# A change to a kernel

A Trainium2 kernel in Tile. Each change is traced through the code before it is run; then its result is given, and at the end why.

## The inputs

The reference program's inputs, by name, type and shape:

~~~text
x: float32 [16, 1024, 256]
adj: float32 [16, 1024, 1024]
L0_gnn_W_w: float32 [256, 256]
L0_gnn_W_b: float32 [256]
L0_gnn_a_w: float32 [512]
L0_gnn_a_b: float32 [1]
L1_gnn_weight: float32 [256, 256]
L1_gnn_bias: float32 [256]
L2_gnn_W_ioux: float32 [512, 256]
L2_gnn_b_ioux: float32 [512]
L2_gnn_W_iouh: float32 [512, 256]
L2_gnn_b_iouh: float32 [512]
L2_gnn_W_coux: float32 [256, 256]
L2_gnn_b_coux: float32 [256]
L2_gnn_W_couh: float32 [256, 256]
L2_gnn_b_couh: float32 [256]
L3_gnn_epsilon: float32 []
L3_gnn_W1: float32 [256, 1024]
L3_gnn_b1: float32 [1024]
L3_gnn_rms_weight: float32 [1024]
L3_gnn_W2: float32 [1024, 256]
L3_gnn_b2: float32 [256]
~~~

## The kernel

This version passes the check below. Parts that the changes do not touch are left out, as marked.

~~~python
from collections import deque
from contextlib import ExitStack
import concourse.bass as bass
import concourse.tile as tile
from concourse import mybir
from concourse.masks import make_identity
from concourse._compat import with_exitstack
F32 = mybir.dt.float32
AF = mybir.ActivationFunctionType
ALU = mybir.AluOpType
AX = mybir.AxisListType
PSUM = bass.MemoryType.PSUM
DRAM = bass.MemoryType.DRAM
P = 128
B, N, D, H = 16, 1024, 256, 1024
NT = N // P
DC = D // P
HC = H // P
S = 16
NS = P // S
G2 = 2
GB = B // G2
GR = GB * S
KS = (1, 1, 2, 2, 2, 2, 2, 5)
BASES = (1, 1, 2, 2, 2, 2, 2, 4)
LN_EPS = 1e-5
RMS_EPS = 1e-6
DEG_EPS = 1e-5
def bcast_row(ap, n):
    return bass.AP(tensor=ap.tensor, offset=ap.offset, ap=[[0, P], [1, n]])
@with_exitstack
def gnn_stack(ctx: ExitStack, tc: tile.TileContext, a: dict, out: bass.AP):
    nc = tc.nc
    const = ctx.enter_context(tc.tile_pool(name="const", bufs=1))
    dram = ctx.enter_context(tc.tile_pool(name="dram", bufs=1, space=DRAM))
    ident = const.tile([P, P], F32, name="ident")
    make_identity(nc, ident)
    ones = const.tile([P, P], F32, name="ones")
    nc.vector.memset(ones, 1.0)
    mhalf = const.tile([P, 1], F32, name="mhalf")
    nc.vector.memset(mhalf, -0.5)
    x2_d = dram.tile([B, N, D], F32, name="x2_d")
    he_d = dram.tile([B, N, D], F32, name="he_d")
    heT_d = dram.tile([B, P, DC, N], F32, name="heT_d")
    hn_d = dram.tile([B, N, D], F32, name="hn_d")
    hs_d = [[dram.tile([GB * P, D], F32, name=f"hs{t}_{g}_d") for g in range(G2)] for t in range(NT)]
    near_d = dram.tile([NT * B * P, P + S], F32, name="near_d")
    next_d = dram.tile([B, NT - 1, P, P - S], F32, name="next_d")
    order_d = dram.tile([2, NT, NS, B, S], mybir.dt.int32, name="order_d")
    step = const.tile([P, P], F32, name="step")
    nc.gpsimd.iota(step, pattern=[[1, P]], base=0, channel_multiplier=0, allow_small_or_imprecise_dtypes=True)
    place = const.tile([P, NT * B], F32, name="place")
    dinv = const.tile([P, B, NT], F32, name="dinv")
    def rows(ap):
        return ap.rearrange("(t p) d -> p t d", p=P)
    def inv_sqrt(pool, src, eps, shape, name, mul=1.0):
        t = pool.tile(shape, F32, name=name + "_v")
        if mul == 1.0:
            nc.vector.tensor_scalar(t, src, eps, None, op0=ALU.add)
        else:
            nc.vector.tensor_scalar(t, src, mul, eps, op0=ALU.mult, op1=ALU.add)
        r = pool.tile(shape, F32, name=name)
        nc.gpsimd.tensor_tensor(r, t, mhalf.to_broadcast(shape), ALU.pow)
        return r
    def ln_relu(small, big, x):
        mv = small.tile([P, NT, 2], F32, name="mv")
        for t in range(NT):
            st = small.tile([P, 6], F32, name="st", bufs=4)
            nc.vector.bn_stats(st, x[:, t])
            nc.vector.bn_aggr(mv[:, t], st)
        rs = inv_sqrt(small, mv[:, :, 1], LN_EPS, [P, NT], "rs")
        h = big.tile([P, NT, D], F32, name="h", bufs=2)
        for t in range(NT):
            nc.vector.tensor_scalar(h[:, t], x[:, t], mv[:, t, 0:1], rs[:, t : t + 1],
                                    op0=ALU.subtract, op1=ALU.mult)
            nc.scalar.activation(h[:, t], h[:, t], AF.Relu)
        return h
    base_d = dram.tile([B, P, DC, P], F32, name="base_d")
    more = [const.tile([1, N // S], mybir.dt.int32, name=f"more{k}") for k in range(2)]
    def orders(pool, psum):
        def piece(j0):
            nz = pool.tile([P, S, P], F32, name="ad")
            for t in range(NT):
                nc.sync.dma_start(nz[t * B : (t + 1) * B], a["adj"][:, t * P + j0 : t * P + j0 + S, t * P : (t + 1) * P])
            nc.vector.tensor_scalar(nz[:, :, j0:], nz[:, :, j0:], 0.0, 2.0, op0=ALU.not_equal, op1=ALU.mult)
            return nz
        def tile_(name, n=P):
            return pool.tile([P, n], F32, name="o_" + name)
        chain = tile_("chain")
        nc.vector.memset(chain, 1.0)
        for j0 in range(0, P, S):
            nz = piece(j0)
            for j in range(j0, min(j0 + S, P - 1)):
                nc.vector.scalar_tensor_tensor(chain[:, j + 1 :], nz[:, j - j0, j + 1 :], chain[:, j : j + 1],
                                               chain[:, j + 1 :], op0=ALU.mult, op1=ALU.max)
            yield
        key = tile_("key")
        nc.vector.tensor_scalar(key, step, 1 / 256, 1.0, op0=ALU.mult, op1=ALU.add)
        nc.vector.tensor_mul(key, key, chain)
        junk = tile_("junk")
        pos = tile_("pos")
        for i in range(P):
            nc.vector.scalar_tensor_tensor(junk, key, key[:, i : i + 1], ones, op0=ALU.is_lt, op1=ALU.mult,
                                           accum_out=pos[:, i : i + 1])
            if i % 32 == 31:
                yield
        pt = psum.tile([P, 512], F32, name="pt")
        nc.tensor.transpose(pt[:, :P], pos, ident)
        nc.vector.tensor_copy(place, pt[:, :P])
        yield
        node = tile_("key")
        for p in range(P):
            nc.vector.scalar_tensor_tensor(junk, pos, float(p), step, op0=ALU.is_equal, op1=ALU.mult,
                                           accum_out=node[:, p : p + 1])
            if p % 32 == 31:
                yield
        first = tile_("first", 2)
        nc.gpsimd.iota(first[:, :1], pattern=[[0, 1]], base=0, channel_multiplier=P, allow_small_or_imprecise_dtypes=True)
        of8 = tile_("of8", GB)
        nc.vector.tensor_reduce(of8, ident.rearrange("p (q r) -> p r q", r=GB), AX.X, ALU.add)
        nc.vector.scalar_tensor_tensor(junk[:, :GB], step[:, :GB], float(P), of8, op0=ALU.mult, op1=ALU.mult,
                                       accum_out=first[:, 1:])
        for k in range(2):
            table = pool.tile([P, P], mybir.dt.int32, name="o_table")
            nc.vector.tensor_scalar(junk, node, first[:, k : k + 1], None, op0=ALU.add)
            nc.vector.tensor_copy(table, junk)
            for t in range(NT):
                nc.sync.dma_start(order_d[k, t].rearrange("s b i -> b s i"),
                                  table[t * B : (t + 1) * B].rearrange("b (s i) -> b s i", i=S))
        yield
        sub = tile_("sub")
        nc.vector.memset(sub, 0.0)
        for s in range(1, NS):
            nc.vector.scalar_tensor_tensor(sub, pos, float(s * S), sub, op0=ALU.is_ge, op1=ALU.add)
        nc.vector.memset(chain, 1.0)
        for j0 in range(0, P, S):
            nz = piece(j0)
            for j in range(j0, min(j0 + S, P - 1)):
                row = nz[:, j - j0, j + 1 :]
                nc.vector.scalar_tensor_tensor(row, sub[:, j + 1 :], sub[:, j : j + 1], row, op0=ALU.is_equal, op1=ALU.mult)
                nc.vector.scalar_tensor_tensor(chain[:, j + 1 :], row, chain[:, j : j + 1], chain[:, j + 1 :],
                                               op0=ALU.mult, op1=ALU.max)
            yield
        top = tile_("top", NS)
        for s in range(NS):
            nc.vector.scalar_tensor_tensor(junk, sub, float(s), chain, op0=ALU.is_equal, op1=ALU.mult)
            nc.vector.tensor_reduce(top[:, s : s + 1], junk, AX.X, ALU.max)
        most = pool.tile([1, NS, NT], F32, name="o_most")
        for s0 in range(0, NS, 4):
            pt = psum.tile([P, 512], F32, name="pt")
            for s in range(4):
                nc.tensor.transpose(pt[:1, s * P : (s + 1) * P], top[:, s0 + s : s0 + s + 1], ident)
            nc.vector.tensor_reduce(most[:, s0 : s0 + 4].rearrange("o s t -> o (s t)"),
                                    pt[:1].rearrange("o (q b) -> o q b", b=B), AX.X, ALU.max)
        need = pool.tile([1, NS, NT], F32, name="o_need")
        nc.vector.memset(need, 1.0)
        for k in range(1, S):
            nc.vector.scalar_tensor_tensor(need, most, 2.0 ** k, need, op0=ALU.is_ge, op1=ALU.add)
        for k in range(2):
            left = pool.tile([1, NT, NS], F32, name="o_left")
            for s in range(NS):
                nc.vector.tensor_scalar(left[:, :, s], need[:, s], float(KS[s] + k), 0.0, op0=ALU.subtract, op1=ALU.max)
            nc.vector.tensor_copy(more[k], left.rearrange("o t s -> o (t s)"))
        yield
    def layers_0_1():
        with ExitStack() as st:
            wp = st.enter_context(tc.tile_pool(name="w01", bufs=1))
            big = st.enter_context(tc.tile_pool(name="big01", bufs=1))
            small = st.enter_context(tc.tile_pool(name="small01", bufs=2))
            psum = st.enter_context(tc.tile_pool(name="psum01", bufs=2, space=PSUM))
            w0 = wp.tile([P, DC, D], F32, name="w0")
            nc.sync.dma_start(w0, a["W_wT"].rearrange("(c p) e -> p c e", p=P))
            w1 = wp.tile([P, DC, D], F32, name="w1")
            nc.sync.dma_start(w1, a["weight"].rearrange("(c p) e -> p c e", p=P))
            vec = {}
            for name, n in (("W_b", D), ("bias", D)):
                vec[name] = wp.tile([P, n], F32, name=name + "_sb")
                nc.sync.dma_start(vec[name], bcast_row(a[name], n))
            we = big.tile([P, DC, D + 1], F32, name="ad")
            nc.sync.dma_start(we[:, :, :D], a["W_w"].rearrange("(c p) d -> p c d", p=P))
            a2 = wp.tile([P, DC], F32, name="a2")
            with nc.allow_non_contiguous_dma(reason="two vectors, once"):
                nc.sync.dma_start(we[:, :, D], a["W_b"].rearrange("(c p) -> p c", p=P))
                nc.sync.dma_start(a2, a["a_w"][D:].rearrange("(c p) -> p c", p=P))
            pv = psum.tile([P, D + 1], F32, name="pmm")
            for c in range(DC):
                nc.tensor.matmul(pv, a2[:, c : c + 1].to_broadcast([P, P]), we[:, c], start=c == 0, stop=c == DC - 1)
            v = wp.tile([P, D + 1], F32, name="v")
            nc.vector.tensor_copy(v, pv)
            gs = [wp.tile([P, NT, 32], F32, name=f"gs{i}") for i in range(2)]
            for g in gs:
                nc.vector.memset(g, 0.0)
                nc.vector.memset(g[:, :, 1:2], 1.0)
            sel = wp.tile([P, 2], F32, name="sel")
            nc.vector.tensor_reduce(sel, ident.rearrange("p (q r) -> p r q", r=32)[:, :2], AX.X, ALU.add)
            def stats(x):
                mv = small.tile([P, NT, 2], F32, name="mv")
                for t in range(NT):
                    s6 = small.tile([P, 6], F32, name="s6", bufs=4)
                    nc.vector.bn_stats(s6, x[:, t])
                    nc.vector.bn_aggr(mv[:, t], s6)
                rs = inv_sqrt(small, mv[:, :, 1], LN_EPS, [P, NT], "rs")
                return mv, rs
            def normed(x, scale, mv, name, bufs):
                shift = small.tile([P, NT], F32, name="shift")
                nc.vector.scalar_tensor_tensor(shift, mv[:, :, 0], -1.0, scale, op0=ALU.mult, op1=ALU.mult)
                h = big.tile([P, NT, D], F32, name=name, bufs=bufs)
                for t in range(NT):
                    nc.scalar.activation(h[:, t], x[:, t], AF.Relu, bias=shift[:, t : t + 1], scale=scale[:, t : t + 1])
                return h
            def sums(at, h, ag):
                def part(n0, c):
                    pa = psum.tile([P, 512], F32, name="pa")
                    for mt in range(NT):
                        nc.tensor.matmul(pa, h[:, mt, c * P : (c + 1) * P], at[n0 // 512][:, mt],
                                         start=mt == 0, stop=mt == NT - 1)
                    if c == 0:
                        nc.scalar.copy(ag[:, c, n0 : n0 + 512], pa)
                    else:
                        nc.vector.tensor_copy(ag[:, c, n0 : n0 + 512], pa)
                return [lambda n0=n0, c=c: part(n0, c) for n0 in (0, 512) for c in range(DC)]
            at, x, q, g, h1, h2, dis = {}, {}, {}, {}, {}, {}, {}
            def load(b):
                x[b] = big.tile([P, NT, D], F32, name="x", bufs=3)
                nc.sync.dma_start(x[b], rows(a["x"][b]))
                at[b] = []
                load_half(b)
            def load_half(b):
                n0 = 512 * len(at[b])
                half = big.tile([P, NT, 512], F32, name="at", bufs=5)
                for t in range(0, NT, 4):
                    nc.sync.dma_start(half[:, t : t + 4], rows(a["adjT"][b])[:, t : t + 4, n0 : n0 + 512])
                at[b].append(half)
            def prepare(b):
                mv, rs = stats(x[b])
                yield
                q[b] = big.tile([P, NT, D], F32, name="q")
                f = small.tile([P, NT], F32, name="f")
                for t in range(NT):
                    nc.vector.tensor_scalar(q[b][:, t], x[b][:, t], mv[:, t, 0:1], 0.0, op0=ALU.subtract, op1=ALU.max)
                    junk = small.tile([P, D], F32, name="junk", bufs=1)
                    nc.vector.scalar_tensor_tensor(junk, q[b][:, t], rs[:, t : t + 1], v[:, :D],
                                                   op0=ALU.mult, op1=ALU.mult, accum_out=f[:, t : t + 1])
                    nc.gpsimd.tensor_tensor(x[b][:, t], x[b][:, t], vec["W_b"], ALU.add)
                g[b] = gs[b % 2]
                nc.scalar.activation(g[b][:, :, 0], f, AF.Exp, bias=v[:, D : D + 1])
                yield
                rg = small.tile([P, NT], F32, name="rg")
                nc.vector.tensor_mul(rg, rs, g[b][:, :, 0])
                for t in range(NT):
                    nc.scalar.activation(q[b][:, t], q[b][:, t], AF.Copy, scale=rg[:, t : t + 1])
                yield
            def layer_0(b, between):
                ds = big.tile([P, N], F32, name="ds")
                for n0 in (0, 512):
                    pd = psum.tile([P, 512], F32, name="pd")
# ... lines 257 to 261 left out
                ag = big.tile([P, DC, N], F32, name="ag", bufs=2)
# ... lines 263 to 266 left out
                pn = psum.tile([P, NT, 2], F32, name="pmm")
                for nt in range(NT):
                    nc.tensor.matmul(pn[:, nt], ds[:, nt * P : (nt + 1) * P], sel, start=True, stop=True)
                rc = small.tile([P, NT], F32, name="rc")
                nc.vector.reciprocal(rc, pn[:, :, 0])
                deg = small.tile([P, NT], F32, name="deg")
                nc.vector.tensor_copy(deg, pn[:, :, 1])
                for nt in range(NT):
                    po = psum.tile([P, D], F32, name="pmm")
                    for c in range(DC):
                        nc.tensor.matmul(po, ag[:, c, nt * P : (nt + 1) * P], w0[:, c], start=c == 0, stop=c == DC - 1)
                    nc.vector.scalar_tensor_tensor(x[b][:, nt], po, rc[:, nt : nt + 1], x[b][:, nt],
                                                   op0=ALU.mult, op1=ALU.add)
                dis[b] = inv_sqrt(small, deg, DEG_EPS, [P, NT], "dis")
                zero = small.tile([P, NT], F32, name="zero")
                nc.vector.tensor_scalar(zero, deg, 0.0, None, op0=ALU.is_equal)
                safe = small.tile([P, NT], F32, name="safe")
                nc.vector.tensor_add(safe, deg, zero)
                nc.vector.reciprocal(safe, safe)
                nc.vector.tensor_scalar(zero, zero, -1.0, 1.0, op0=ALU.mult, op1=ALU.add)
                nc.vector.tensor_mul(dinv[:, b], safe, zero)
            def reshape(b):
                mv, rs = stats(x[b])
                rd = small.tile([P, NT], F32, name="rd")
                nc.vector.tensor_mul(rd, rs, dis[b])
                h1[b] = normed(x[b], rd, mv, "h1", 2)
                for t in range(NT):
                    nc.gpsimd.tensor_tensor(x[b][:, t], x[b][:, t], vec["bias"], ALU.add)
            def layer_1(b, between):
                ag = big.tile([P, DC, N], F32, name="ag", bufs=2)
                for part in sums(at[b], h1[b], ag):
                    part()
                    if between:
                        between.pop(0)()
                for nt in range(NT):
                    po = psum.tile([P, D], F32, name="pmm")
                    for c in range(DC):
                        nc.tensor.matmul(po, ag[:, c, nt * P : (nt + 1) * P], w1[:, c], start=c == 0, stop=c == DC - 1)
                    nc.vector.scalar_tensor_tensor(x[b][:, nt], po, dis[b][:, nt : nt + 1], x[b][:, nt],
                                                   op0=ALU.mult, op1=ALU.add)
                nc.gpsimd.dma_start(rows(x2_d[b]), x[b])
                mv, rs = stats(x[b])
                h2[b] = normed(x[b], rs, mv, "h2", 2)
                nc.gpsimd.dma_start(rows(he_d[b]), h2[b])
            def put_in_order(b):
                ad = big.tile([P, NT, 2 * P], F32, name="ad")
                nc.sync.dma_start(ad[:, 0, P:], a["adjT"][b, :P, :P])
                nc.sync.dma_start(ad[:, 1:], bass.AP(tensor=a["adjT"].tensor, offset=a["adjT"].offset + b * N * N + P * N,
                                                     ap=[[N, P], [P * N + P, NT - 1], [1, 2 * P]]))
                ab = big.tile([P, NT, P], F32, name="ab")
                nc.sync.dma_start(ab, rows(a["adj"][b])[:, :, :P])
                if b not in h2:
                    h2[b] = big.tile([P, NT, D], F32, name="h2", bufs=2)
                    nc.sync.dma_start(h2[b], rows(he_d[b]))
                to = big.tile([P, NT, P], F32, name="to")
                nc.vector.tensor_tensor(to, step[:, None].to_broadcast([P, NT, P]),
                                        place.rearrange("i (t b) -> i t b", b=B)[:, :, b : b + 1].to_broadcast([P, NT, P]),
                                        ALU.is_equal)
                nc.gpsimd.affine_select(out=ad[:, :, P:], in_=ad[:, :, P:], compare_op=ALU.is_gt, fill=0.0, base=0,
                                        pattern=[[0, NT], [-1, P]], channel_multiplier=1)
                nc.gpsimd.affine_select(out=ab[:, 0], in_=ab[:, 0], compare_op=ALU.is_ge, fill=0.0, base=0,
                                        pattern=[[-1, P]], channel_multiplier=1)
                nc.gpsimd.tensor_tensor(ad[:, :, P:], ad[:, :, P:], dinv[:, b][:, :, None].to_broadcast([P, NT, P]), ALU.mult)
                nc.gpsimd.tensor_tensor(ad[:, 1:, :P], ad[:, 1:, :P],
                                        dinv[:, b, 1:][:, :, None].to_broadcast([P, NT - 1, P]), ALU.mult)
                yield
                hT = big.tile([P, DC, N], F32, name="hT")
                for c in range(DC):
                    for t0 in range(0, NT, 4):
                        pt = psum.tile([P, 512], F32, name="pt")
                        for t in range(4):
                            nc.tensor.matmul(pt[:, t * P : (t + 1) * P], h2[b][:, t0 + t, c * P : (c + 1) * P], to[:, t0 + t],
                                             start=True, stop=True)
                        if c == 0:
                            nc.scalar.copy(hT[:, c, t0 * P : (t0 + 4) * P], pt)
                        else:
                            nc.vector.tensor_copy(hT[:, c, t0 * P : (t0 + 4) * P], pt)
                    if c == DC - 1:
                        nc.gpsimd.dma_start(heT_d[b], hT)
                    yield
                ao = big.tile([P, NT, 2 * P], F32, name="hT")
                nc.gpsimd.memset(ao[:, NT - 1, P : P + S], 0.0)
                for t0 in range(0, NT, 2):
                    pt = psum.tile([P, 2, 2, P], F32, name="pt")
                    for t in (t0, t0 + 1):
                        nc.tensor.matmul(pt[:, t - t0, 0], ad[:, t, P:], to[:, t], start=True, stop=True)
                        if t + 1 < NT:
                            nc.tensor.matmul(pt[:, t - t0, 1], ad[:, t + 1, :P], to[:, t + 1], start=True, stop=True)
                    n = 4 * P if t0 + 2 < NT else 3 * P
                    got = ao[:, t0 : t0 + 2].rearrange("p t n -> p (t n)")[:, :n]
                    pt = pt.rearrange("p t k n -> p (t k n)")[:, :n]
                    if t0 % 4 == 0:
                        nc.scalar.copy(got, pt)
                    else:
                        nc.vector.tensor_copy(got, pt)
                        yield
                nc.gpsimd.dma_start(near_d.rearrange("(t b j) n -> b j t n", t=NT, b=B)[b], ao[:, :, : P + S])
                nc.gpsimd.dma_start(next_d[b].rearrange("t j n -> j t n"), ao[:, : NT - 1, P + S :])
                pb = psum.tile([P, 512], F32, name="pt")
                for j in range(NT):
                    nc.tensor.matmul(pb[:, :D], ab[:, j], h2[b][:, j], start=j == 0, stop=j == NT - 1)
                bs = small.tile([P, D], F32, name="bo", bufs=1)
                nc.scalar.activation(bs, pb[:, :D], AF.Copy, scale=dinv[:, b, 0:1])
                yield
                pt = psum.tile([P, 512], F32, name="pt")
                for c in range(DC):
                    nc.tensor.matmul(pt[:, c * P : (c + 1) * P], bs[:, c * P : (c + 1) * P], to[:, 0], start=True, stop=True)
                bo = small.tile([P, DC, P], F32, name="bo", bufs=1)
                nc.vector.tensor_copy(bo, pt[:, :D].rearrange("p (c i) -> p c i", c=DC))
                nc.gpsimd.dma_start(base_d[b], bo)
                del h2[b]
                yield
            when = {4: (0, 1), 5: (2, 3)}
            when.update({b + 2: (b,) for b in range(4, B)})
            parts_of_orders = orders(big, psum)
            load(0)
            load_half(0)
            for _ in prepare(0):
                pass
            for i in range(B + 2):
                if i + 1 < B:
                    load(i + 1)
                jobs = []
                for b in when.get(i, ()):
                    if b < i - 2:
                        del h2[b]
                    job = put_in_order(b)
                    next(job)
                    jobs += [lambda job=job: next(job)] * 6
                per = -(-len(jobs) // 4)
                slots = [jobs[k * per : (k + 1) * per] for k in range(4)]
                def slot():
                    for part in slots.pop(0):
                        part()
                    next(parts_of_orders, None)
                if i < B:
                    layer_0(i, [slot] * 4)
                while slots:
                    slot()
                between = []
                if i < B:
                    between.append(lambda: reshape(i))
                if i + 1 < B:
                    rows_of = prepare(i + 1)
                    between += [lambda: next(rows_of)] * 3
                    second = between[1]
                    between[1] = lambda: (load_half(i + 1), second())
                if 1 <= i <= B:
                    layer_1(i - 1, between)
                for part in between:
                    part()
    def layer_2():
        with ExitStack() as st:
            wp = st.enter_context(tc.tile_pool(name="w2", bufs=1))
            psum = st.enter_context(tc.tile_pool(name="psum2", bufs=1, space=PSUM))
            wh = wp.tile([P, DC, 3 * D], F32, name="wh")
            wx = wp.tile([P, DC, 3 * D], F32, name="wx")
            def load_w(t, io, co):
                nc.sync.dma_start(t[:, :, : 2 * D], a[io].rearrange("(c p) e -> p c e", p=P))
                nc.sync.dma_start(t[:, :, 2 * D :], a[co].rearrange("(c p) e -> p c e", p=P))
            load_w(wx, "W_iouxT", "W_couxT")
            br = wp.tile([P, DC], F32, name="br")
            br2 = wp.tile([P, DC], F32, name="br2")
            with nc.allow_non_contiguous_dma(reason="biases, once"):
                nc.sync.dma_start(br, a["b_ioux"][:D].rearrange("(c p) -> p c", p=P))
                nc.sync.dma_start(br2, a["b_iouh"][:D].rearrange("(c p) -> p c", p=P))
            nc.vector.tensor_add(br, br, br2)
            bzc = wp.tile([P, 2 * D], F32, name="bzc")
            bzc2 = wp.tile([P, 2 * D], F32, name="bzc2")
            for t, io, co in ((bzc, "b_ioux", "b_coux"), (bzc2, "b_iouh", "b_couh")):
                nc.sync.dma_start(t[:, :D], bcast_row(a[io][D:], D))
                nc.sync.dma_start(t[:, D:], bcast_row(a[co], D))
            nc.vector.tensor_add(bzc, bzc, bzc2)
            own = wp.tile([P, GB], F32, name="own")
            nc.vector.tensor_reduce(own, ident.rearrange("p (b j) -> p b j", b=GB), AX.X, ALU.add)
            before = wp.tile([P, GB, S], F32, name="before")
            nc.gpsimd.affine_select(out=before.rearrange("p b i -> p (b i)"), in_=ones, compare_op=ALU.is_gt, fill=0.0,
                                    base=0, pattern=[[1, P]], channel_multiplier=-1)
            nc.vector.tensor_mul(before, before, own[:, :, None].to_broadcast([P, GB, S]))
            big = st.enter_context(tc.tile_pool(name="big2", bufs=2))
            work = st.enter_context(tc.tile_pool(name="work2", bufs=2))
            def base_tasks(t, bxt):
                jts = [j for j in range(NT) if j != t - 1]
                loaded, state = {}, {}
                def load(b):
                    ab = big.tile([P, NT, P], F32, name="ab")
                    nc.sync.dma_start(ab, rows(a["adj"][b])[:, :, t * P : (t + 1) * P])
                    hb = big.tile([P, NT, D], F32, name="hb")
                    if t > 2:
                        nc.sync.dma_start(hb[:, : t - 2], rows(hn_d[b])[:, : t - 2])
                    if t > 1:
                        nc.sync.dma_start(hb[:, t - 2], hs_d[t - 2][b // GB][b % GB * P : (b % GB + 1) * P])
                    nc.sync.dma_start(hb[:, t:], rows(he_d[b])[:, t:])
                    loaded[b] = ab, hb
                def mask(b):
                    ab, _ = loaded[b]
                    nc.gpsimd.affine_select(out=ab[:, t], in_=ab[:, t], compare_op=ALU.is_ge, fill=0.0, base=0,
                                            pattern=[[-1, P]], channel_multiplier=1)
                def summed(b, pb):
                    if b not in state:
                        to = big.tile([P, P], F32, name="to")
                        nc.vector.tensor_scalar(to, step, place[:, t * B + b : t * B + b + 1], None, op0=ALU.is_equal)
                        state[b] = [to]
                        bs = big.tile([P, D], F32, name="bs")
                        nc.scalar.activation(bs, pb, AF.Copy, scale=dinv[:, b, t : t + 1])
                        state[b].append(bs)
                def task(b, k, held):
                    def run():
                        if k == 0:
                            if b == 0:
                                mask(0)
                            if b + 1 < B:
                                load(b + 1)
                            held.append(psum.tile([P, D], F32, name="pf", bufs=3))
                        pb = held[0]
                        ab, hb = loaded[b]
                        nc.tensor.matmul(pb, ab[:, jts[k]], hb[:, jts[k]], start=k == 0, stop=k == len(jts) - 1)
                        if k == len(jts) - 3 and b + 1 < B:
                            mask(b + 1)
                        if k == len(jts) - 1:
                            del loaded[b]
                            return lambda: summed(b, pb)
                    return 0.43, run
                def turn(b, held):
                    def run():
                        summed(b, held[0])
                        to, bs = state.pop(b)
                        pt = psum.tile([P, DC, P], F32, name="pf", bufs=3)
                        for c in range(DC):
                            nc.tensor.matmul(pt[:, c], bs[:, c * P : (c + 1) * P], to, start=True, stop=True)
                        return lambda: nc.vector.tensor_copy(bxt[:, :, b], pt)
                    return 0.44, run
                load(0)
                tasks = deque()
                for b in range(B):
                    held = []
                    tasks.append([task(b, k, held) for k in range(len(jts))])
                    if b:
                        tasks[-1].insert(2, last)
                    last = turn(b, held)
                tasks[-1].append(last)
                return tasks
            def last_tasks(t, bxt):
                n = P - S
                loaded = {}
                def load(b0):
                    ao = big.tile([P, 2, n], F32, name="ao")
                    nc.sync.dma_start(ao, next_d[b0 : b0 + 2, t - 1].rearrange("b p i -> p b i"))
                    hr = big.tile([P, 2, D], F32, name="hr")
                    nc.sync.dma_start(hr, hs_d[t - 1][b0 // GB][b0 % GB * P : (b0 % GB + 2) * P]
                                      .rearrange("(b p) d -> p b d", p=P))
                    loaded[b0] = ao, hr
                def task(b):
                    def run():
                        b0 = b - b % 2
                        ao, hr = loaded[b0]
                        if b % 2 == 0 and b + 2 < B:
                            load(b + 2)
                        pl = psum.tile([P, DC, n], F32, name="pf", bufs=3)
                        for c in range(DC):
                            nc.tensor.matmul(pl[:, c], hr[:, b - b0, c * P : (c + 1) * P], ao[:, b - b0],
                                             start=True, stop=True)
                        to = bxt[:, :, b, S:]
                        return lambda: nc.vector.tensor_add(to, to, pl)
# ... lines 531 to 533 left out
            def load_he(t):
                he = big.tile([P, DC, B, P], F32, name="he")
                for c in range(DC):
                    nc.sync.dma_start(he[:, c], heT_d[:, :, c, t * P : (t + 1) * P].rearrange("b p i -> p b i"))
                return he
            table = [wp.tile([P, G2, NT, NS], mybir.dt.int32, name=f"table{k}") for k in range(2)]
# ... lines 540 to 544 left out
            def row(k, g, t, s):
                return bass.IndirectOffsetOnAxis(ap=table[k][:, g, t, s : s + 1], axis=0)
            class Sub:
                def __init__(self, t, s):
                    self.s = s
                    self.n = P - s * S + (S if t + 1 < NT else 0)
                    self.aj = big.tile([P, G2, P + S], F32, name="aj")
                    for g in range(G2):
                        nc.gpsimd.indirect_dma_start(out=self.aj[:, g], out_offset=None, in_=near_d[:, :],
                                                     in_offset=row(0, g, t, s))
                def own(self):
                    j0 = self.s * S
                    self.ai = big.tile([P, G2, GB * S], F32, name="ai")
                    for g in range(G2):
                        nc.gpsimd.tensor_tensor(self.ai[:, g].rearrange("p (b i) -> p b i", b=GB),
                                                self.aj[:, g, j0 : j0 + S][:, None].to_broadcast([P, GB, S]), before, ALU.mult)
                def behind(self):
                    n, j0 = self.n - S, (self.s + 1) * S
                    self.bd = None
                    if n > 0:
                        self.bd = big.tile([P, G2, GB, P], F32, name="bd")
                        for g in range(G2):
                            nc.gpsimd.tensor_tensor(
                                self.bd[:, g, :, :n], self.aj[:, g, j0 : j0 + n][:, None].to_broadcast([P, GB, n]),
                                own[:, :, None].to_broadcast([P, GB, n]), ALU.mult)
            class Gates:
                def __init__(self, he, s):
                    self.hs = big.tile([P, DC, G2 * GR], F32, name="hs")
                    for c in range(DC):
                        nc.gpsimd.tensor_copy(self.hs[:, c].rearrange("p (b i) -> p b i", b=B),
                                              he[:, c, :, s * S : (s + 1) * S])
                    self.gr = big.tile([P, DC, G2 * GR], F32, name="gr")
                    self.gz = big.tile([P, G2, 2 * D], F32, name="gz")
                    self.tasks = [lambda k=k: self.z(k) for k in range(G2)] + [lambda k=k: self.r(k) for k in range(DC)]
                def r(self, e):
                    pg = psum.tile([P, 2 * D], F32, name="pf", bufs=3)
                    for c in range(DC):
                        nc.tensor.matmul(pg[:, : G2 * GR], wx[:, c, e * P : (e + 1) * P], self.hs[:, c],
                                         start=c == 0, stop=c == DC - 1)
                    return lambda: nc.scalar.activation(self.gr[:, e], pg[:, : G2 * GR], AF.Identity,
                                                        bias=br[:, e : e + 1])
                def z(self, g):
                    pg = psum.tile([P, 2 * D], F32, name="pf", bufs=3)
                    for c in range(DC):
                        nc.tensor.matmul(pg, self.hs[:, c, g * GR : (g + 1) * GR], wx[:, c, D:],
                                         start=c == 0, stop=c == DC - 1)
                    return lambda: nc.vector.tensor_add(self.gz[:, g], pg, bzc)
                def seed_r(self):
                    nc.scalar.activation(pr, self.gr, AF.Copy)
                def seed_zc(self):
                    nc.scalar.activation(pc, self.gz[:, :, D:], AF.Copy)
                    nc.vector.tensor_copy(pz, self.gz[:, :, :D])
            def next_block(h, bd, n, start):
                for c in range(DC):
                    for g in range(G2):
                        nc.tensor.matmul(pnx[:, c, g * GR : (g + 1) * GR], h[:, g, c * P : (c + 1) * P],
                                         bd[:, g, :, n : n + S], start=start and c == 0 and g == 0, stop=True,
                                         skip_group_check=True)
            def far_tasks(bxt, h, sub):
                bd, s = sub.bd, sub.s
                far = P - (s + 2) * S
                def task(g, c, b4):
                    def run():
                        pf = psum.tile([P, 4, far], F32, name="pf", bufs=3)
                        nc.tensor.matmul(pf, h[:, g, c * P : (c + 1) * P], bd[:, g, b4 : b4 + 4, S : S + far],
                                         start=True, stop=True)
                        to = bxt[:, c, g * GB + b4 : g * GB + b4 + 4, P - far :]
                        return lambda: nc.vector.tensor_add(to, to, pf)
                    return 0.0067 * far, run
# ... lines 614 to 619 left out
            pr = psum.tile([P, DC, G2 * GR], F32, name="pr")
            pz = psum.tile([P, G2, D], F32, name="pz")
            pc = psum.tile([P, G2, D], F32, name="pc")
            pnx = psum.tile([P, DC, G2 * GR], F32, name="pnx")
            def add(to, lhsT, rhs):
                nc.tensor.matmul(to, lhsT, rhs, start=False, stop=True, skip_group_check=True)
            late = []
            def evict():
                while late:
                    late.pop(0)()
            def change(dh, x, ai, fill):
                px = psum.tile([P, DC, G2 * GR], F32, name="pa")
# ... lines 632 to 636 left out
                dx = work.tile([P, DC, G2 * GR], F32, name="dx", bufs=1)
# ... lines 638 to 642 left out
            def round_(dx, x, rx, h, fill, to):
                for e in range(DC):
                    for c in range(DC):
                        add(pr[:, e], wh[:, c, e * P : (e + 1) * P], dx[:, c])
                xr = psum.tile([P, G2, D], F32, name="pa")
                for g in range(G2):
                    for c in range(DC):
                        nc.tensor.transpose(xr[:, g, c * P : (c + 1) * P], x[:, c, g * GR : (g + 1) * GR], ident)
                for g in range(G2):
                    for c in range(DC):
                        add(pz[:, g], dx[:, c, g * GR : (g + 1) * GR], wh[:, c, D : 2 * D])
                evict()
                r = work.tile([P, DC, G2 * GR], F32, name="r")
                drx = r
                if rx is not None:
                    drx = work.tile([P, DC, G2 * GR], F32, name="drx", bufs=1)
# ... lines 659 to 663 left out
                z = work.tile([P, G2, D], F32, name="z")
                nc.scalar.activation(z, pz, AF.Sigmoid)
                w = work.tile([P, G2, D], F32, name="w")
                nc.scalar.activation(w, pz, AF.Sigmoid, scale=-1.0)
                for g in range(G2):
                    for c in range(DC):
                        add(pc[:, g], drx[:, c, g * GR : (g + 1) * GR], wh[:, c, 2 * D :])
                nc.vector.tensor_mul(z, z, xr)
                if h is not None:
                    nc.vector.tensor_sub(z, z, h)
                fill()
                hc = work.tile([P, G2, D], F32, name="hc", bufs=1)
# ... lines 676 to 681 left out
            def one_more(x, rx, h, ho, ai, tasks=()):
                tasks = list(tasks)
                def fill():
                    if tasks:
                        late.append(tasks.pop(0)())
                fill()
                dh = work.tile([P, G2, D], F32, name="dh", bufs=1)
# ... lines 689 to 697 left out
            with tc.manual_schedule(engines={mybir.EngineType.PE, mybir.EngineType.DVE, mybir.EngineType.Activation, mybir.EngineType.Pool}):
# ... lines 699 to 701 left out
                bxt = big.tile([P, DC, B, P], F32, name="bxt")
# ... lines 703 to 714 left out
                for t in range(NT):
                    base_todo = deque()
                    if t + 1 < NT:
                        bxt_next = big.tile([P, DC, B, P], F32, name="bxt")
                        base_todo = base_tasks(t + 1, bxt_next)
                    n_more = [nc.values_load_multi_w_load_instructions(
                        more[k][0:1, t * NS : (t + 1) * NS], min_val=0, max_val=S,
                        skip_runtime_bounds_check_because="a chain has at most S links")[1] for k in range(2)]
                    for s in range(NS):
                        ahead = (t, s + 1) if s + 1 < NS else (t + 1, 0)
                        K = KS[s]
# ... lines 726 to 731 left out
                        else:
# ... lines 733 to 740 left out
                            while any(lists):
                                i = max(range(2), key=lambda i: len(lists[i]) / max(sizes[i], 1))
                                todo.append(lists[i].pop(0))
                        total = sum(cost for cost, _ in todo)
                        spent = part = 0.0
                        def fill(weight):
                            nonlocal spent, part
                            part += weight
                            while todo and (part > 0.999 or spent + 0.5 * todo[0][0] < part * total):
                                cost, task = todo.pop(0)
                                spent += cost
                                late.append(task() or (lambda: None))
                        unit = 1 / (1.5 + 2.1 * K - 0.8)
                        x = work.tile([P, DC, G2 * GR], F32, name="x")
# ... lines 755 to 766 left out
                        h = work.tile([P, G2, D], F32, name="h")
                        ho = work.tile([P, G2, D], F32, name="ho")
# ... lines 769 to 777 left out
                        for k in range(1, K):
                            dx = change(dh, x, sub.ai, lambda: fill(0.8 * unit))
                            if k < K - 1:
                                dh = work.tile([P, G2, D], F32, name="dh", bufs=1)
                                rx = round_(dx, x, rx, ho, lambda: fill(1.3 * unit), dh)
                                nc.gpsimd.tensor_tensor(ho, ho, dh, ALU.add)
                            else:
                                rx = round_(dx, x, rx, None, lambda: fill(1.0), h)
# ... lines 786 to 804 left out
                        if s + 1 < NS:
                            near = psum.tile([P, DC, G2 * GR], F32, name="pa")
# ... lines 807 to 817 left out
    def layer_3():
        with ExitStack() as st:
            wp = st.enter_context(tc.tile_pool(name="w3", bufs=1))
            big = st.enter_context(tc.tile_pool(name="big3", bufs=2))
            small = st.enter_context(tc.tile_pool(name="small3", bufs=2))
            psum = st.enter_context(tc.tile_pool(name="psum3", bufs=2, space=PSUM))
            w1 = wp.tile([P, DC, H], F32, name="w1")
            nc.sync.dma_start(w1, a["W1"].rearrange("(c p) e -> p c e", p=P))
            w2 = wp.tile([P, HC, D], F32, name="w2")
            nc.sync.dma_start(w2, a["W2"].rearrange("(c p) e -> p c e", p=P))
            b1 = wp.tile([P, HC], F32, name="b1")
            rw = wp.tile([P, HC], F32, name="rw")
# ... lines 830 to 832 left out
            b2 = wp.tile([P, D], F32, name="b2")
            nc.sync.dma_start(b2, bcast_row(a["b2"], D))
            eps = wp.tile([P, 1], F32, name="eps")
            nc.sync.dma_start(eps, bcast_row(a["epsilon"], 1))
            eye = wp.tile([P, P], F32, name="eye")
            nc.vector.tensor_scalar(eye, ident, eps, None, op0=ALU.mult)
            NH = 512
            at, x, hn, h = {}, {}, {}, {}
            def load(b):
                x[b] = big.tile([P, NT, D], F32, name="x", bufs=3)
                hn[b] = big.tile([P, NT, D], F32, name="hn", bufs=1)
                nc.sync.dma_start(x[b], rows(x2_d[b]))
                nc.sync.dma_start(hn[b][:, : NT - 1], rows(hn_d[b])[:, : NT - 1])
                nc.sync.dma_start(hn[b][:, NT - 1], hs_d[NT - 1][b // GB][b % GB * P : (b % GB + 1) * P])
                at[b] = big.tile([P, NT, N], F32, name="at")
                for t in range(0, NT, 2):
                    nc.sync.dma_start(at[b][:, t : t + 2], rows(a["adjT"][b])[:, t : t + 2])
            def prepare(b):
                for t in range(NT):
                    nc.gpsimd.tensor_tensor(at[b][:, t, t * P : (t + 1) * P], at[b][:, t, t * P : (t + 1) * P], eye, ALU.add)
                nc.vector.tensor_add(x[b], x[b], hn[b])
                h[b] = ln_relu(small, big, x[b])
                for t in range(NT):
                    nc.gpsimd.tensor_tensor(x[b][:, t], x[b][:, t], b2, ALU.add)
            def sums(b):
                ag = big.tile([P, DC, N], F32, name="ag")
                def part(n0, c):
                    pa = psum.tile([P, NH], F32, name="pa")
                    for mt in range(NT):
                        nc.tensor.matmul(pa, h[b][:, mt, c * P : (c + 1) * P], at[b][:, mt, n0 : n0 + NH],
                                         start=mt == 0, stop=mt == NT - 1)
                    if c == 0:
                        nc.scalar.copy(ag[:, c, n0 : n0 + NH], pa)
                    else:
                        nc.vector.tensor_copy(ag[:, c, n0 : n0 + NH], pa)
                return ag, [lambda n0=n0, c=c: part(n0, c) for n0 in range(0, N, NH) for c in range(DC)]
            def inner(ag, n0, between):
                hh = big.tile([P, HC, NH], F32, name="hh")
                ss = small.tile([P, NH], F32, name="ss")
                for k in range(HC):
                    ph = psum.tile([P, NH], F32, name="ph")
# ... lines 874 to 876 left out
                    sq = ss if k == 0 else small.tile([P, NH], F32, name="sq")
                    nc.scalar.activation(sq, ph, AF.Square, bias=b1[:, k : k + 1])
                    nc.vector.tensor_scalar(hh[:, k], ph, b1[:, k : k + 1], None, op0=ALU.add)
                    if k:
                        nc.gpsimd.tensor_tensor(ss, ss, sq, ALU.add)
                    if k in between:
                        between[k]()
                return hh, ss
            def norm(hh, ss):
                got = {}
                def mean():
                    pq = psum.tile([P, NH // P], F32, name="pq", bufs=1)
                    for n in range(NH // P):
                        nc.tensor.matmul(pq[:, n : n + 1], ss[:, n * P : (n + 1) * P], ones[:, 0:1], start=True, stop=True)
                    got["rms"] = inv_sqrt(small, pq, RMS_EPS, [P, NH // P], "rms", mul=1.0 / H)
                def spread():
                    pr = psum.tile([P, NH], F32, name="pr", bufs=1)
                    for n in range(NH // P):
                        nc.tensor.transpose(pr[:, n * P : (n + 1) * P], got["rms"][:, n : n + 1].to_broadcast([P, P]), ident)
                    got["pr"] = pr
                def apply(quarter):
                    for k in (2 * quarter, 2 * quarter + 1):
                        nc.vector.tensor_mul(hh[:, k], hh[:, k], got["pr"])
                        nc.scalar.activation(hh[:, k], hh[:, k], AF.Silu, scale=rw[:, k : k + 1])
                return mean, spread, apply
            def outer(b, hh, n0, apply=None):
                for k in range(NH // P):
                    t = n0 // P + k
                    po = psum.tile([P, D], F32, name="po")
                    for c in range(HC):
                        nc.tensor.matmul(po, hh[:, c, k * P : (k + 1) * P], w2[:, c], start=c == 0, stop=c == HC - 1)
                    if apply:
                        apply(k)
                    nc.vector.tensor_add(x[b][:, t], x[b][:, t], po)
# ... lines 911 to 943 left out
def kernel(**inputs):
# ... lines 945 to 976 left out
    for name, v in given.items():
        v = np.ascontiguousarray(v)
        arrays["in_" + name] = v
        aps[name] = nc.dram_tensor("in_" + name, v.shape, mybir.dt.from_np(v.dtype), kind="ExternalInput").ap()
    out = nc.dram_tensor("out_0", (B, N, D), F32, kind="ExternalOutput").ap()
# ... lines 982 to 986 left out
~~~

## The check

Each version is built for the chip and then run in the instruction-level simulator with its race detector on. The run must end, and the outputs must be finite and agree with the reference within bounds. A version can fail by a data race, a semaphore race, a deadlock, NaN or inf, wrong values, a read of memory that it has not written, or a refusal by the build. The simulator fills memory that was never written with NaN and refuses most reads of bytes that still belong to an earlier tile. Tile gives a tile its slot at its first write; tiles of one tag take their slots in the order in which the code first writes them, while other ready work may be reordered; a deadlock over slots is found when the kernel is built.

## Change 1, to the kernel above

~~~diff
--- before.py
+++ after.py
@@ -21,7 +21,7 @@
 G2 = 2
 GB = B // G2
 GR = GB * S
-KS = (1, 1, 2, 2, 2, 2, 2, 5)
+KS = (1, 1, 1, 1, 1, 2, 2, 4)
 BASES = (1, 1, 2, 2, 2, 2, 2, 4)
 LN_EPS = 1e-5
 RMS_EPS = 1e-6
@@ -78,25 +78,36 @@
     base_d = dram.tile([B, P, DC, P], F32, name="base_d")
     more = [const.tile([1, N // S], mybir.dt.int32, name=f"more{k}") for k in range(2)]
     def orders(pool, psum):
-        def piece(j0):
+        def piece(j0, op, value):
             nz = pool.tile([P, S, P], F32, name="ad")
             for t in range(NT):
                 nc.sync.dma_start(nz[t * B : (t + 1) * B], a["adj"][:, t * P + j0 : t * P + j0 + S, t * P : (t + 1) * P])
-            nc.vector.tensor_scalar(nz[:, :, j0:], nz[:, :, j0:], 0.0, 2.0, op0=ALU.not_equal, op1=ALU.mult)
+            nc.vector.tensor_scalar(nz[:, :, j0:], nz[:, :, j0:], 0.0, value, op0=op, op1=ALU.mult)
             return nz
         def tile_(name, n=P):
             return pool.tile([P, n], F32, name="o_" + name)
-        chain = tile_("chain")
-        nc.vector.memset(chain, 1.0)
+        TOP = 1000.0
+        bins = tile_("bins")
+        nc.vector.memset(bins, TOP)
+        open_, below, held, fit = tile_("open", S), tile_("below", S), tile_("held", S), tile_("fit", S + 1)
+        nc.vector.tensor_scalar(open_, step[:, :S], -1.0, TOP - 1, op0=ALU.mult, op1=ALU.add)
+        nc.vector.tensor_scalar(below, open_, 1.0, None, op0=ALU.add)
+        nc.vector.memset(held, 0.0)
         for j0 in range(0, P, S):
-            nz = piece(j0)
-            for j in range(j0, min(j0 + S, P - 1)):
-                nc.vector.scalar_tensor_tensor(chain[:, j + 1 :], nz[:, j - j0, j + 1 :], chain[:, j : j + 1],
-                                               chain[:, j + 1 :], op0=ALU.mult, op1=ALU.max)
+            nz = piece(j0, ALU.is_equal, 2 * TOP)
+            for j in range(j0, j0 + S):
+                mine = bins[:, j : j + 1]
+                nc.vector.scalar_tensor_tensor(fit[:, :S], below, mine, open_, op0=ALU.is_le, op1=ALU.mult)
+                nc.vector.tensor_scalar(fit[:, S:], mine, 1.0, TOP - 1 - S, op0=ALU.subtract, op1=ALU.min)
+                nc.vector.tensor_reduce(mine, fit, AX.X, ALU.max)
+                nc.vector.scalar_tensor_tensor(held, open_, mine, held, op0=ALU.is_equal, op1=ALU.add)
+                nc.vector.scalar_tensor_tensor(open_, held, float(S), open_, op0=ALU.is_lt, op1=ALU.mult)
+                if j + 1 < P:
+                    nc.vector.scalar_tensor_tensor(bins[:, j + 1 :], nz[:, j - j0, j + 1 :], mine, bins[:, j + 1 :],
+                                                   op0=ALU.add, op1=ALU.min)
             yield
         key = tile_("key")
-        nc.vector.tensor_scalar(key, step, 1 / 256, 1.0, op0=ALU.mult, op1=ALU.add)
-        nc.vector.tensor_mul(key, key, chain)
+        nc.vector.scalar_tensor_tensor(key, bins, -256.0, step, op0=ALU.mult, op1=ALU.add)
         junk = tile_("junk")
         pos = tile_("pos")
         for i in range(P):
@@ -132,9 +143,10 @@
         nc.vector.memset(sub, 0.0)
         for s in range(1, NS):
             nc.vector.scalar_tensor_tensor(sub, pos, float(s * S), sub, op0=ALU.is_ge, op1=ALU.add)
+        chain = tile_("bins")
         nc.vector.memset(chain, 1.0)
         for j0 in range(0, P, S):
-            nz = piece(j0)
+            nz = piece(j0, ALU.not_equal, 2.0)
             for j in range(j0, min(j0 + S, P - 1)):
                 row = nz[:, j - j0, j + 1 :]
                 nc.vector.scalar_tensor_tensor(row, sub[:, j + 1 :], sub[:, j : j + 1], row, op0=ALU.is_equal, op1=ALU.mult)
@@ -376,8 +388,8 @@
                 nc.gpsimd.dma_start(base_d[b], bo)
                 del h2[b]
                 yield
-            when = {4: (0, 1), 5: (2, 3)}
-            when.update({b + 2: (b,) for b in range(4, B)})
+            when = {6: (0, 1), 7: (2, 3), 8: (4, 5), 9: (6, 7)}
+            when.update({b + 2: (b,) for b in range(8, B)})
             parts_of_orders = orders(big, psum)
             load(0)
             load_half(0)
@@ -415,6 +427,7 @@
                     layer_1(i - 1, between)
                 for part in between:
                     part()
+                next(parts_of_orders, None)
     def layer_2():
         with ExitStack() as st:
             wp = st.enter_context(tc.tile_pool(name="w2", bufs=1))
~~~

### Trace

1. The diff, hunk by hunk.
 - `KS` goes from (1,1,2,2,2,2,2,5) to (1,1,1,1,1,2,2,4). `BASES` stays. It feeds `left`, `K`, `unit` and the round loops of layer 2.
 - `piece` takes an op and a value, on SBUF tag `ad`.
 - The first chain loop becomes a bin packing on new tags `o_bins`, `o_open`, `o_below`, `o_held`, `o_fit`. `o_chain` goes.
 - `key` is computed from `bins`.
 - The second chain tile is a new allocation of tag `o_bins`, and its `piece` call passes the old op and value.
 - `when` is moved later: 6, 7, 8, 9 in pairs, then `b + 2` from b = 8.
 - One more `next(parts_of_orders, None)` runs per `i`.

2. Initial values. `step[:, :S]` is 0..15, so `open_` = 999..984 and `below` = 1000..985. `held` is cleared, `bins` is 1000 everywhere. `fit[:, :S]` and `fit[:, S:]` are both written before `tensor_reduce(mine, fit, ...)`, covering all 17 columns. Nothing is read unwritten.

3. First trip, j = 0. `mine` = 1000. `below <= 1000` holds for all 16, so `fit` = 999..984, and the last column is min(999, 983) = 983. The max is 999. `held[0]` becomes 1. `nz` is 2000 without an edge and 0 with one, so `bins[k]` becomes min(1000, 999) for a successor and min(1000, 2999) otherwise. Middle trip: when bin 0 holds 16, `held < 16` is 0 and `open_[0]` becomes 0, so it cannot win again; `below[0]` remains 1000 but multiplies 0. A node whose earliest predecessor limit is 984 finds no open bin and gets min(983, 983) = 983; the next link gets 982. The lowest possible value stays above 850, so `mine` never equals a closed 0. Last trip, j = 127: the bin is chosen and the `if j + 1 < P` skips the empty slice.

4. Does the order remain topological? Every candidate is at most `mine - 1`, and `mine` is the minimum over predecessors' values. So each successor has a strictly smaller value. `key = -256 * bins + step` has magnitude at most 256000, below 2^24, hence exact in fp32. Larger bin value sorts first; `step` < 128 < 256 makes keys distinct, so `pos` is a permutation and `place` and `node` remain valid.

5. Operands. Each new instruction is VectorE on SBUF fp32 with [P, n] shapes and [P, 1] pointer scalars, all starting at partition 0, which avoids the different-quadrant input case. Same-engine read-after-write is frequent: `tensor_reduce` writes `mine` and the next instruction uses it as a scalar. The Trainium skill's VectorE page says the drain alone does not make this safe and a semaphore is needed. This code is outside any critical or manually ordered region, and Tile tracks those accesses and emits waits. In-place `held`, `open_` and `bins` use identical ranges, so there is no shifted overlap.

6. Tag `o_bins`, one slot. The first tile's last reader is the `key` instruction. The second tile's first write, `nc.vector.memset(chain, 1.0)`, follows `pos`, `place`, `node` and `sub`. Its release needs no later instruction, so no cycle. Its `piece` call still gives 2.0 for an edge, so `need` means the same as before.

7. Space in layers 0 and 1, bytes per partition.
 - `const`: five tiles of 512, `mhalf` 32, `more` 512: 3104.
 - `w01`: 4096 + 2048 + 32 + 1056 + 2048 + 32 = 9312.
 - `big01` without orders: `ad` 8192, `ag` 16384, `at` 81920, `x` 24576, `q` 8192, `h1` 16384, `h2` 16384, `ds`, `ab`, `to` 4096 each, `hT` 8192: 192512.
 - Orders: six of 512 = 3072; open, below and held 192; fit 96; first, of8 and top 96; most, need and left 768: 4224.
 - `small01`: two 1024 tiles plus 1024 of small ones: 3072.
 The sum is 212224. With 224 KiB less 16 KiB of scratch the limit is about 212,800, leaving about 600. The growth is 288. Lines 257 to 266 are partly left out; an unseen tile there could matter, but no printed line shows one. The visible total fits, narrowly.

8. Generator timing. Yields: 8 + 4 + 1 + 4 + 1 + 8 + 1 = 27. There are four slots plus one extra call per `i`, so 5 per trip. `place` is written at call 13, at i = 2. Call 27 comes at i = 5 and 30 calls are made before i = 6. The first `put_in_order` at i = 6 reads `place` long after. Formerly `piece` and `put_in_order` interleaved on the single `ad` slot; now they do not overlap at all.

9. Coverage by `when`: 0..7 in i = 6..9, and 8..15 in i = 10..17, inside `range(B + 2)`. Each b appears once. `jobs` has 12 or 6 entries; the generator has six yields after the first (2 + 2 + 1 + 1), matching `* 6`.

10. Could `h2` with two slots stick? At i = 6, 7, 8 both graphs satisfy `b < i - 2` and are reloaded from `he_d`. At i = 9, 6 < 7 is reloaded and 7 is kept. Its tile was created by `layer_1(7)` at i = 8. The allocation order is kept 7, reload 6, then h2[8] in `layer_1(8)`, after the slots of i = 9 have traced all reads of both. At i = 10, b = 8 is kept. Reloads wait on the tracked `he_d` write, so no DRAM race either.

11. Rounds. `left` uses `KS[s] + k`, clamped at 0, so lowering `KS` raises the dynamic counts by up to the same amount. `need` is at most 16 and K at least 1, so `more` is at most 15, within `max_val=S`. Fewer static rounds are therefore compensated. The lines that consume `n_more` are left out.

12. `BASES` against `KS`: the sum of `BASES` is 16 = B, consistent with handing out the base groups, independent of K. At K = 1 `unit` = 1/2.8, already used for s = 0 and 1. The question is whether the three `pf` buffers can be overrun between `evict()` calls at s = 2..4. Far work gives 8 `pf` tiles at each of them, as at s = 1, and base groups use one tile per seven tasks plus one for the turn, so two groups add two more tiles than one group. The left-out lines settle the exact positions of the evictions. Nothing printed shows a cycle; a residual doubt remains.

13. Weighing. No certain fault appears. The riskiest new storage is the 288 bytes, with about 600 visibly left. The riskiest new access is the scalar `mine` rewritten and reread in place, closed by Tile's tracking of the `bins` accesses. The correctness of the sort is closed by `tensor_scalar(fit[:, S:], mine, 1.0, TOP - 1 - S, ...)`, which keeps every fallback value below its predecessors. The forecast is a pass, with doubts left for the unseen K = 1 scheduling and the tight space.

Verdict before the run: it passes the check (chance of passing: 80 in 100).

### Result

The version passed the check. It also gave the right result on a Trainium2 chip.

## Why change 1 passed

A near version deadlocked:

~~~text
DeadlockException: Deadlock detected!
Tile ad_4869 (needed by I-4870, InstDMACopy from kernel.py::84) is waiting for a slot of tag 'ad' (without tag= or offset=, a tile's tag is its name) of pool 'big01' (bufs=1); all of that tag's slots are held by ad_4784.
Tile ab_5454 (needed by I-5455, InstDMACopy from kernel.py::330) is waiting for a slot of tag 'ab' (without tag= or offset=, a tile's tag is its name) of pool 'big01' (bufs=1); all of that tag's slots are held by ab_4787.
[cut]
~~~

From that version to this one:

~~~diff
--- before.py
+++ after.py
@@ -106,6 +106,5 @@
                     nc.vector.scalar_tensor_tensor(bins[:, j + 1 :], nz[:, j - j0, j + 1 :], mine, bins[:, j + 1 :],
                                                    op0=ALU.add, op1=ALU.min)
-                if j % 8 == 7:
-                    yield
+            yield
         key = tile_("key")
         nc.vector.scalar_tensor_tensor(key, bins, -256.0, step, op0=ALU.mult, op1=ALU.add)
@@ -429,4 +428,5 @@
                 for part in between:
                     part()
+                next(parts_of_orders, None)
     def layer_2():
         with ExitStack() as st:
~~~

The easiest place to break was tag `ad` of pool `big01`, with one slot. `piece` and `put_in_order` both allocate it, and both feed it in code order.

In this version `orders` yields 8 + 4 + 1 + 4 + 1 + 8 + 1 = 27 times. Four slots plus the added `next(parts_of_orders, None)` give 5 calls per trip. The last `piece` falls in call 26, at i = 5. The first `put_in_order` is at i = 6, so no `piece` stands between a job's loads and its reads.

The near version yields at `if j % 8 == 7`, 16 times in the first loop, 35 in all, with 4 calls per trip. Its second set of pieces falls in calls 27 to 34, at i = 6 to 8, amid the jobs. Its message names exactly that: a DMA of `piece` waits for `ad_4784`, and a job's `ab_5454` waits for `ab_4787`. The holders are likely the second job of a pair, whose reads come in later slots. The rest of the cycle is cut.

Interleaving alone is not always fatal: the kernel before the change had pieces at i = 4 to 6 beside its jobs and passed. The slot order is the stated Tile rule; the deadlock comes from the message.

The trace in hindsight. The forecast was right. Step 8 decided it: 27 yields, 5 calls per trip, and the pieces done before i = 6. The final weighing put the space total and `mine` first and left out the single `ad` slot, which the near run shows to be the sharper risk. The recount of step 7 gives 212224 bytes with about 600 left; the build's acceptance settles that doubt. The pass also settles, for this input, the K = 1 evictions of step 12 and the use of `n_more` in step 11, both of which rested on left-out lines.

To carry over. When a change moves generator yields or the trips at which jobs start, count calls against yields and check whether two users of a one-slot tag now alternate between one user's load and its last read.
